# A change to a kernel

A Trainium2 kernel in raw Bass. Each change is traced through the code before it is run; then its result is given, and at the end why.

## The inputs

The reference program's inputs, by name, type and shape:

~~~text
x: float32 [3125, 64]
src: int32 [50000]
dst: int32 [50000]
edge_attr_64: float32 [50000, 64]
edge_type_8: int32 [50000]
edge_weight: float32 [50000]
L0_gnn_W1: float32 [128, 192]
L0_gnn_b1: float32 [128]
L0_gnn_W2: float32 [128, 384]
L0_gnn_b2: float32 [128]
L0_gnn_W3: float32 [64, 384]
L0_gnn_b3: float32 [64]
L1_gnn_W1: float32 [8, 64, 64]
L1_gnn_root1: float32 [64, 64]
L1_gnn_b1: float32 [64]
L1_gnn_W2: float32 [8, 64, 64]
L1_gnn_root2: float32 [64, 64]
L1_gnn_b2: float32 [64]
L2_gnn_W1: float32 [64, 64]
L2_gnn_b1: float32 [64]
L2_gnn_W2: float32 [64, 64]
L2_gnn_b2: float32 [64]
L3_gnn_W1_msg: float32 [128, 64]
L3_gnn_b1_msg: float32 [64]
L3_gnn_W1_app: float32 [128, 64]
L3_gnn_b1_app: float32 [64]
L3_gnn_W2_msg: float32 [128, 64]
L3_gnn_b2_msg: float32 [64]
L3_gnn_W2_app: float32 [128, 64]
L3_gnn_b2_app: float32 [64]
~~~

## The kernel

This version passes the check below. Parts that the changes do not touch are left out, as marked.

~~~python
from contextlib import ExitStack
import concourse.bass as bass
from concourse import mybir
FP32 = mybir.dt.float32
BF16 = mybir.dt.bfloat16
I32 = mybir.dt.int32
ALU = mybir.AluOpType
ACT = mybir.ActivationFunctionType
AX = mybir.AxisListType
P = 128
NODES = 3125
EDGES = 50000
F = 64
HID = 128
# ... lines 15 to 17 left out
NB = -(-NODES // P)
FULLB = NODES // P
LASTN = NODES - FULLB * P
ROWS = NB * P
COLS = EDGES // P
TAIL = EDGES - COLS * P
EC = COLS + 1
SENT = NB * P
GRP = 8
RING = 4
TILES = -(-((EDGES + NB * (P - 1)) // P + 1) // (GRP * RING)) * GRP * RING
ITERS = TILES // (GRP * RING)
GPP = TILES // GRP
# ... lines 31 to 36 left out
assert SSTEPS * 2 * SCOL == COLS
DCOL = 16
DSTEPS = TILES // (2 * DCOL)
assert DSTEPS * 2 * DCOL == TILES
# ... lines 41 to 51 stand in the diff
BANK = 512
NG = 5
GB = NB // NG
assert NG * GB == NB
# ... lines 56 to 60 left out
GATHERS = [n for n, q in enumerate(PASSES) if not q.get("dense")]
DENSE = [n for n, q in enumerate(PASSES) if q.get("dense")]
# ... lines 63 to 68 stand in the diff
    "tag3": dict(k=[HID], d=3 * F, d2=0),
    "rgcn1": dict(k=[F], d=TYPES * F, d2=F),
# ... lines 71 to 83 left out
def gnn_kernel(nc, a, out):
    ctx = ExitStack()
    with ctx:
        def sb(name, shape, dt=FP32):
            return ctx.enter_context(nc.sbuf_tensor(name, shape, dt))
        def sem(name):
            return ctx.enter_context(nc.semaphore(name))
# ... lines 91 to 94 left out
        adj = dram("adj", ((NB + 1) * P, ROWS))
        adj_n = dram("adj_n", ((NB + 1) * P, ROWS))
# ... lines 97 to 99 left out
        iota_f = sb("iota_f", [P, P])
        part_i = sb("part_i", [P, 1], I32)
        part_f = sb("part_f", [P, 1])
        ident = sb("ident", [P, P])
# ... lines 104 to 113 left out
        sel_ring = sb("sel_ring", [P, RING, GRP, P])
        flat_sel = sel_ring[:, :, :, :].rearrange("p s g c -> p (s g c)")
        work = flat_sel[:, 0:9 * TILES].rearrange("p (n c) -> p n c", n=9)
        blk_f, key_f = work[:, 0, :], work[:, 1, :]
# ... lines 118 to 126 stand in the diff
        adj_ring = big[:, :].rearrange("p (j c) -> p j c", j=NCH)
        slot_ring = sb("slot_ring", [P, 2, DCOL], I32)
        tot = sb("tot", [P, NB + 1])
        base = sb("base", [P, NB + 1])
# ... lines 131 to 134 left out
        blk64 = sb("blk64", [1, TILES], I32)
# ... lines 136 to 144 left out
        place_i = sb("place_i", [1, PATCHES], I32)
        row_src = sb("row_src", [P, TILES], I32)
        row_typed = sb("row_typed", [P, TILES], I32)
        loc_dst = sb("loc_dst", [P, TILES])
# ... lines 149 to 160 left out
        p_w, p_blk, p_id, p_iota, p_trash, p_tmp = (
            area[:, o + n * PATCHES:o + (n + 1) * PATCHES] for n in range(6))
        o = NB * TYPES * F
        p_src, p_loc, p_keep = (area[:, o + n * PATCHES:o + (n + 1) * PATCHES] for n in range(3))
        p_iota_i = p_tmp.bitcast(I32)
# ... lines 166 to 172 left out
        xf = nodes("xf", HID)
        agg = nodes("agg", HID)
        h1 = area[:, 0:NB * HID].rearrange("p (b d) -> p b d", b=NB)
        hop = area[:, NB * HID:2 * NB * HID].rearrange("p (b d) -> p b d", b=NB)
        part = area[:, 2 * NB * HID:3 * NB * HID].rearrange("p (b d) -> p b d", b=NB)
# ... lines 178 to 187 stand in the diff
        mean = sb("mean", [P, NB])
# ... lines 189 to 191 left out
        cnt = sb("cnt", [P, NB])
        has = sb("has", [P, NB])
        inv = [sb(f"inv{k}", [P, NB]) for k in range(2)]
# ... lines 195 to 208 left out
        b_msg = [sb(f"b_msg{k}", [P, F]) for k in range(2)]
# ... lines 210 to 216 stand in the diff
        MSG0 = 6 * BANK
        pool_steps = sem("pool_steps")
        sp_steps = sem("sp_steps")
        pe_steps = sem("pe_steps")
# ... lines 221 to 229 left out
        cleared_n = sem("cleared_n")
# ... lines 231 to 236 stand in the diff
        ranked = sem("ranked")
# ... lines 238 to 249 left out
        chosen_read = sem("chosen_read")
# ... lines 251 to 261 stand in the diff
        table_stored = sem("table_stored")
# ... lines 263 to 266 left out
        sel_ready = sem("sel_ready")
        summed = sem("summed")
        acc_done = sem("acc_done")
        acc_saved = sem("acc_saved")
# ... lines 271 to 295 left out
        block = ctx.enter_context(nc.Block())
        @block.sync
        def _(sp):
# ... lines 299 to 353 left out
            def load_chunks(table, c0):
                for c in range(MCH):
                    if c0 + c >= 2:
                        sp.wait_ge(chunk_used, c0 + c - 1)
# ... lines 358 to 368 left out
            sp.wait_ge(scattered[1], D_USED[1])
# ... lines 370 to 388 stand in the diff
                        sp.wait_ge(adj_used, b * NCH + (NB * NCH * n + j + 1))
                        sp.dma_start(adj_ring[:, j, :], matrix[bass.ds(b * P, P), j * CHB * P:(j + 1) * CHB * P])\
                            .then_inc(adj_in[j], 16)
            for n in range(ND):
# ... lines 393 to 400 stand in the diff
                sp.wait_ge(table_made, g + 1)
                staged = wide if PASSES[n].get("typed") else t64[:, :, :]
                sp.dma_start(tables[n].rearrange("(p b) d -> p (b d)", p=P), staged.rearrange("p b d -> p (b d)"))\
                    .then_inc(table_stored, 16)
# ... lines 405 to 412 stand in the diff
                            sp.wait_ge(summed, i * RING + (GPP * g + s + 1))
                            sp.dma_start(attr_ring[:, s, :, :],
                                         edge_table[:, bass.ds(i * (RING * GRP) + s * GRP, GRP), META:REC])\
# ... lines 416 to 421 left out
        def _(pool):
            nc.gpsimd.iota(iota_i[:, :], pattern=[[1, P]], base=0, channel_multiplier=0).then_inc(iota_made, 1)
            nc.gpsimd.iota(part_i[:, :], pattern=[[0, 1]], base=0, channel_multiplier=1).then_inc(iota_made, 1)
            nc.gpsimd.iota(tile0_i[:, :], pattern=[[P, TILES]], base=0, channel_multiplier=0).then_inc(iota_made, 1)
# ... lines 426 to 429 left out
            pool.wait_ge(filled_s, 16 * len(fill_parts(TILES)))
            with pool.Fori(0, SSTEPS) as i:
                for h in range(2):
                    pool.wait_ge(slots_ready, i * 2 + h + 1)
                    pool.wait_ge(attr_in[h], i * 16 + 16)
                    pool.sem_inc(pool_steps, 1)
# ... lines 436 to 443 left out
            with pool.Fori(0, DSTEPS) as i:
                for h in range(2):
                    pool.wait_ge(slots_ready, i * 2 + (2 * SSTEPS + 1 + h + 1))
                    pool.wait_ge(attr_in[h], i * 16 + (a0[h] + 16))
                    pool.sem_inc(pool_steps, 1)
                    for j in range(DCOL):
# ... lines 450 to 457 stand in the diff
                with pool.Fori(0, ITERS) as i:
                    for s in range(RING):
                        pool.wait_ge(idx_ready, i * RING + (g0 + s + 1))
                        pool.sem_inc(pool_steps, 1)
# ... lines 462 to 467 left out
        def _(pe):
# ... lines 469 to 493 left out
            choose([src_t, shift_t, loc_t, w_t])
# ... lines 495 to 513 stand in the diff
                q = PASSES[n]
                banks = -(-NB * (HID if q.get("dense") else F) // BANK)
                for k in range(banks):
                    last = nc.tensor.matmul(ps[:, k * BANK:(k + 1) * BANK], zeros[:, 0:P], zeros[:, :],
# ... lines 518 to 524 stand in the diff
                nc.tensor.matmul(ps[:, 0:1], zeros[:, 0:P], zeros[:, 0:1],
# ... lines 526 to 562 stand in the diff
                if n:
                    pe.wait_ge(acc_saved, n)
                zero_acc(n)
                with pe.Fori(0, NB) as b:
                    for j in range(NCH):
                        pe.wait_ge(adj_in[j], b * 16 + 16 * (NB * m + 1))
                        for k in range(CHB):
                            c = (j * CHB + k) * P
                            last = nc.tensor.matmul(ps[:, c:c + P], adj_ring[:, j, k * P:(k + 1) * P],
                                                    of[:, bass.ds(b, 1), :].rearrange("p a d -> p (a d)"),
                                                    start=False, stop=False, skip_group_check=True)
                        last.then_inc(adj_used, 1)
                close_pass()
            def sum_group(n, i, s):
# ... lines 577 to 585 stand in the diff
                    pe.wait_ge(att_relu, i * RING + (l0 + s + 1))
                else:
                    pe.wait_ge(gathered[s], i * (16 * GRP) + 16 * GRP * (ITERS * GATHERS.index(n) + 1))
                pe.wait_ge(sel_ready, i * RING + (g + s + 1))
# ... lines 590 to 593 left out
                last.then_inc(summed, 1)
            def turn_attr(l, i, s, first=False):
                n = NPASS - 2 + l
                pe.wait_ge(att_loaded[s], i * 16 + 16 * (ITERS * l + 1))
                if not first:
                    pe.wait_ge(att_ready, i * RING + (GPP * l + s))
                pe.sem_inc(pe_steps, 1)
# ... lines 601 to 612 left out
            def run_pass(n):
# ... lines 614 to 632 left out
                else:
                    m = GATHERS.index(n)
# ... lines 635 to 641 stand in the diff
                    steps(ITERS - 1, last=True)
                close_pass()
            def project(name, inputs, weights, bias=None, weights2=None):
# ... lines 645 to 647 left out
                for g in range(NG):
# ... lines 649 to 662 left out
                    for b in range(GB):
                        for c0, w, bi, dd in ((b * pitch, weights, bias, d), (SECOND0 + b * F, weights2, None, F)):
                            if w is None:
                                continue
                            for k, (wk, kd) in enumerate(zip(w, q["k"])):
                                last = nc.tensor.matmul(ps[:, c0:c0 + dd], xT[0:kd, k, b * P:(b + 1) * P], wk,
                                                        start=k == 0, stop=k + 1 == len(w) and bi is None,
                                                        skip_group_check=True)
                            if bi is not None:
                                last = nc.tensor.matmul(ps[:, c0:c0 + dd], ones[0:1, :], bi, start=False, stop=True,
                                                        skip_group_check=True)
# ... lines 674 to 710 left out
        def _(act):
            def make_records(i, h, waited, n=SCOL):
# ... lines 713 to 717 left out
                nc.scalar.copy(slot_ring[:, h, 0:n], slot_i[0][:, c]).then_inc(slots_ready, 1)
# ... lines 719 to 722 left out
            with act.Fori(1, SSTEPS) as i:
                for h in range(2):
# ... lines 725 to 749 stand in the diff
                    for u in range(2 * NCH):
# ... lines 751 to 757 stand in the diff
                    for k, kd in enumerate(q["k"]):
# ... lines 759 to 763 left out
                        nc.scalar.copy(xT[0:kd, k, :], ps[0:kd, TR0:TR0 + GB * P]).then_inc(turned_sb, 1)
# ... lines 765 to 767 left out
            def attr_out(l, i, s, first=False):
                act.wait_ge(att_turned, i * RING + (GPP * l + s + 1))
                if not first:
                    act.wait_ge(att_projected, i * RING + (GPP * l + s))
                nc.scalar.copy(attrT, ps[0:F, ATT0:ATT0 + GRP * P]).then_inc(att_ready, 1)
# ... lines 773 to 807 left out
        def _(dve):
            done = [0]
            def step(ins):
                ins.then_inc(dve_step, 1)
                done[0] += 1
                dve.wait_ge(dve_step, done[0])
            v = nc.vector
            v.memset(src_i[:, COLS:EC], SENT).then_inc(fill_made, 1)
            v.memset(dst_i[:, COLS:EC], SENT).then_inc(fill_made, 1)
            v.memset(typ_i[:, COLS:EC], 0).then_inc(fill_made, 1)
            v.memset(ew[:, COLS:EC], 0.0).then_inc(fill_made, 1)
# ... lines 819 to 830 left out
            step(v.tensor_copy(iota_f[:, :], iota_i[:, :]))
            step(v.tensor_copy(part_f[:, :], part_i[:, :]))
            v.tensor_copy(tile0_f[:, :], tile0_i[:, :])
# ... lines 834 to 840 stand in the diff
                    v.tensor_scalar(eq[:, bass.ds(b, 1), :].rearrange("p a c -> p (a c)"), blk_f[:, 0:n],
                                    iota_f[:, bass.ds(b, 1)], None, ALU.is_equal).then_inc(dve_step, 1)
                    dve.wait_ge(dve_step, b + (done[0] + 1))
                    row = eq[:, bass.ds(b, 1), :].rearrange("p a c -> p (a c)")
                    v.tensor_tensor_scan(cum[:, bass.ds(b, 1), :].rearrange("p a c -> p (a c)"), row, row, 0.0,
                                         ALU.add, ALU.bypass)
                done[0] += NB + 1
                dve.drain()
                v.tensor_copy(tot[:, :], cum[:, :, n - 1]).then_inc(totals_made, 1)
                dve.wait_ge(totals_summed, k + 1)
                step(v.tensor_scalar(padded_i[:, :], ps[:, BANK:BANK + NB + 1], float(P - 1), None, ALU.add))
                step(v.tensor_scalar(padded_i[:, :], padded_i[:, :], 7, 7, ALU.logical_shift_right,
                                     ALU.logical_shift_left))
                step(v.tensor_copy(padded_f[:, :], padded_i[:, :]))
                step(v.tensor_tensor_scan(start[:, :], padded_f[:, :], padded_f[:, :], 0.0, ALU.add, ALU.bypass))
                step(v.tensor_tensor(start[:, :], start[:, :], padded_f[:, :], ALU.subtract))
                step(v.scalar_tensor_tensor(base[:, :], ps[:, 0:NB + 1], -1.0, start[:, :], ALU.add, ALU.add))
                with dve.Fori(0, NB + 1) as b:
                    c = cum[:, bass.ds(b, 1), :].rearrange("p a c -> p (a c)")
                    v.scalar_tensor_tensor(c, c, base[:, bass.ds(b, 1)],
                                           eq[:, bass.ds(b, 1), :].rearrange("p a c -> p (a c)"),
                                           ALU.add, ALU.mult)
                dve.drain()
                step(v.tensor_reduce(blk_f[:, 0:n], cum.rearrange("p b c -> p c b"), AX.X, ALU.add))
                step(v.tensor_copy(slot_i[k][:, :], blk_f[:, 0:n]))
# ... lines 866 to 875 left out
            def rows_of(to):
                v.scalar_tensor_tensor(to, low_i[:, :], float(NB), blk_i[:, :], ALU.mult, ALU.add)
            def place_of(to, ids):
                step(v.tensor_scalar(to, blk_i[:, :], float(NB - 1), float(-P), ALU.min, ALU.mult))
# ... lines 880 to 886 stand in the diff
                v.tensor_copy(key_f[:, c * MT:(c + 1) * MT], chunk[c % 2][:, :, 1]).then_inc(chunk_used, 1)
# ... lines 888 to 894 stand in the diff
            v.engine_nop().then_inc(ranked, 1)
            with dve.Fori(0, DSTEPS) as i:
# ... lines 897 to 917 left out
            def banks(m):
# ... lines 919 to 957 left out
            v.engine_nop().then_inc(chosen_read, 1)
# ... lines 959 to 966 left out
            step(v.scalar_tensor_tensor(p_tmp[r], p_blk[r], float(P), p_tmp[r], ALU.mult, ALU.add))
            step(v.tensor_scalar(p_blk[r, 0:PATCHES - 1], p_keep[r, 1:PATCHES], -1.0, 1.0, ALU.mult, ALU.add))
            step(v.memset(p_blk[r, PATCHES - 1:PATCHES], 1.0))
# ... lines 970 to 1005 stand in the diff
            step(v.tensor_copy(xf[:, :, 0:F], x[:, :, :]))
            v.engine_nop().then_inc(hop_in, 1)
            def prepare(n, i, s):
                q = PASSES[n]
                g = GPP * GATHERS.index(n) + s
# ... lines 1011 to 1020 stand in the diff
                    prepare(n, 0, 0)
                    prepare(n, 0, 1)
                    def steps(i, last=False):
                        for s in range(RING):
# ... lines 1025 to 1027 left out
                            dve.wait_ge(gathered[s], i * (16 * GRP) + 16 * GRP * (ITERS * GATHERS.index(n) + 1))
                            dve.wait_ge(att_projected, i * RING + (GPP * l + s + 1))
# ... lines 1030 to 1032 left out
                    with dve.Fori(0, ITERS - 1) as i:
                        steps(i)
                    steps(ITERS - 1, last=True)
# ... lines 1036 to 1044 stand in the diff
                        for s in range(RING):
                            if not (last and s >= RING - 2):
                                ni, ns = (i, s + 2) if s + 2 < RING else (i + 1, s + 2 - RING)
# ... lines 1048 to 1058 stand in the diff
                dve.wait_ge(acc_done, n + 1)
            def sums(n):
                return ps[:, 0:NB * F].rearrange("p (b d) -> p b d", d=F)
            def dense_sums(c=0, d=F):
                return ps[:, 0:NB * HID].rearrange("p (b d) -> p b d", d=HID)[:, :, c:c + d]
            def drain_products(name, post):
# ... lines 1065 to 1067 left out
                for g in range(NG):
                    dve.wait_ge(product, q["index"] * NG + g + 1)
                    b = slice(g * GB, (g + 1) * GB)
                    first = ps[:, 0:GB * pitch].rearrange("p (b d) -> p b d", d=pitch)[:, :, 0:d]
                    second = ps[:, SECOND0:SECOND0 + GB * F].rearrange("p (b d) -> p b d", d=F)
                    post(b, first, second).then_inc(product_out, 1)
            def wide_of(t, n=F):
                return t.unsqueeze(2).to_broadcast([P, NB, n])
# ... lines 1076 to 1085 left out
            def signal(s):
                v.engine_nop().then_inc(s, 1)
# ... lines 1088 to 1099 left out
            def hyper(b, first, second):
                return v.tensor_copy(agg[:, b, 0:F], first[:, :, 0:F])
            def message(k):
                def post(b, first, second):
# ... lines 1104 to 1111 stand in the diff
                step(v.tensor_tensor(inv[k][:, :], inv[k][:, :], has[:, :], ALU.mult))
            v.engine_nop().then_inc(att_added, 1)
            def saved(n):
                dve.wait_ge(acc_saved, n)
            dve.wait_ge(acc_done, 1)
            v.tensor_copy(xf[:, :, F:HID], dense_sums()).then_inc(acc_saved, 1)
            saved(1)
            signal(hop_in)
            dve.wait_ge(acc_done, 2)
            v.tensor_copy(agg[:, :, 0:F], dense_sums(F)).then_inc(acc_saved, 1)
# ... lines 1122 to 1126 left out
            dve.wait_ge(acc_done, 3)
            v.tensor_copy(hop, dense_sums(0, HID)).then_inc(acc_saved, 1)
# ... lines 1129 to 1157 left out
            v.tensor_tensor(h64[:, :, :], sums(6), r64[:, :, :], ALU.add).then_inc(acc_saved, 1)
            dve.wait_ge(acc_saved, 7)
# ... lines 1160 to 1164 left out
            v.tensor_tensor(h64[:, :, :], sums(7), r64[:, :, :], ALU.add).then_inc(acc_saved, 1)
            dve.wait_ge(acc_saved, 8)
# ... lines 1167 to 1170 left out
            v.memset(agg[:, :, F + 1:HID], 0.0)
            drain_products("hyper1", hyper)
            dve.wait_ge(product_out, 6 * NG)
# ... lines 1174 to 1188 stand in the diff
                step(v.tensor_tensor(h64[:, :, :], h64[:, :, :], bias, ALU.add))
                if k == 0:
# ... lines 1191 to 1206 left out
            v.tensor_copy(agg[:, :, 0:F], sums(12)).then_inc(acc_saved, 1)
# ... lines 1208 to 1253 left out
~~~

## The check

Each version is built for the chip and then run in the instruction-level simulator with its race detector on. The run must end, and the outputs must be finite and agree with the reference within bounds. A version can fail by a data race, a semaphore race, a deadlock, NaN or inf, wrong values, a read of memory that it has not written, or a refusal by the build. The simulator fills memory that was never written with NaN and refuses most reads of bytes that still belong to an earlier tile.

## Change 1, to the kernel above

~~~diff
--- before.py
+++ after.py
@@ -41,11 +41,14 @@
 MCH = 8
 MT = TILES // MCH
 PST = 10
-PATCHES = -(-(TILES + NB * (NB - 1)) // PST) * PST
+PATCHES = -(-(TILES + NB * (NB - 1)) // (2 * PST)) * 2 * PST
 PSTEPS = PATCHES // PST
+PIN = 2 * PST
+POUT = [2 * PST, PST]
 PBANKS = 5
 CBANKS = 2
-assert PSTEPS <= 2 * GPP and PSTEPS - GPP == GPP - 2
+CSETS = [GPP, PSTEPS - GPP]
+assert CSETS[0] % 2 == CSETS[1] % 2 == 0 and CSETS[1] == GPP - 2
 PH = PATCHES // 2
 TK = 4
 TQ = TILES // TK
@@ -63,6 +66,7 @@
 ND = 6
 CHB = 5
 NCH = NB // CHB
+TB = 5
 PROJ = {
     "tag1": dict(k=[HID, F], d=HID, d2=0),
     "tag2": dict(k=[HID, HID, HID], d=HID, d2=0),
@@ -118,9 +122,6 @@
         blk_i, low_i = work[:, 2, :].bitcast(I32), work[:, 3, :].bitcast(I32)
         src_s, dst_s, w_s, typ_s, bsrc_real = (work[:, k, :] for k in range(4, 9))
         blk2_f = work[:, 1, :]
-        to_ring = flat_sel[:, 0:PST * P].rearrange("p (j c) -> p j c", j=PST)
-        from_ring = flat_sel[:, PST * P:2 * PST * P].rearrange("p (j c) -> p j c", j=PST)
-        patch_ring = flat_sel[:, 2 * PST * P:3 * PST * P].rearrange("p (j c) -> p j c", j=PST)
         big = sb("big", [P, NCH * CHB * P])
         msg_ring = big[:, 0:RING * GRP * F].rearrange("p (s c) -> p s c", s=RING)
         rec_ring = big[:, 0:2 * DCOL * REC].rearrange("p (h c r) -> p h c r", h=2, c=DCOL)
@@ -178,10 +179,14 @@
         t64 = nodes("t64", F)
         r64 = nodes("r64", F)
         h64 = nodes("h64", F)
+        def slots_of(t, n):
+            return t[:, 0:n * P].rearrange("p (j c) -> p j c", j=n)
         flat_agg = agg[:, :, :].rearrange("p b d -> p (b d)")
-        cto_ring = flat_agg[:, 0:PST * P].rearrange("p (j c) -> p j c", j=PST)
-        cfrom_ring = flat_agg[:, PST * P:2 * PST * P].rearrange("p (j c) -> p j c", j=PST)
-        cpatch_ring = xf[:, :, :].rearrange("p b d -> p (b d)")[:, 0:PST * P].rearrange("p (j c) -> p j c", j=PST)
+        flat_xf = xf[:, :, :].rearrange("p b d -> p (b d)")
+        flat_t64 = t64[:, :, :].rearrange("p b d -> p (b d)")
+        to_rings = [slots_of(big[:, :], PIN), slots_of(flat_agg, PIN)]
+        from_rings = [slots_of(flat_sel, PIN), slots_of(flat_xf, PIN)]
+        patch_rings = [slots_of(flat_agg, POUT[0]), slots_of(flat_t64, POUT[1])]
         SUB = [range(0, 3), range(3, CHB)]
         turned_ring = area[:, 0:2 * 3 * P].rearrange("p (u c) -> p u c", u=2)
         xT = sb("xT", [P, 3, GB * P])
@@ -210,7 +215,6 @@
         b_app = [sb(f"b_app{k}", [P, F]) for k in range(2)]
         b_hyp = [sb(f"b_hyp{k}", [P, F]) for k in range(2)]
         ps = ctx.enter_context(nc.psum_tensor("ps", [P, 8 * BANK], FP32))
-        CNT0 = 4 * BANK
         TR0 = 5 * BANK
         SECOND0 = 7 * BANK
         ATT0 = 4 * BANK
@@ -231,6 +235,7 @@
         ct_turned = sem("ct_turned")
         ct_ready = sem("ct_ready")
         ct_used = sem("ct_used")
+        row_saved = sem("row_saved")
         dve_step = sem("dve_step")
         totals_made = sem("totals_made")
         totals_summed = sem("totals_summed")
@@ -251,11 +256,12 @@
         patches_ready = sem("patches_ready")
         to_near = sem("to_near")
         to_ready = sem("to_ready")
+        from_made = sem("from_made")
         from_ready = sem("from_ready")
         patch_made = sem("patch_made")
         patch_summed = sem("patch_summed")
         ring_cleared = sem("ring_cleared")
-        patch_stored = [sem(f"patch_stored{j}") for j in range(PST)]
+        patch_stored = [[sem(f"patch_stored{k}_{j}") for j in range(POUT[k])] for k in range(2)]
         adj_in = [sem(f"adj_in{j}") for j in range(NCH)]
         adj_used = sem("adj_used")
         hop_in = sem("hop_in")
@@ -370,19 +376,23 @@
             load_chunks(edge_table, MCH)
             sp.wait_ge(patches_ready, 1)
             sp.wait_ge(cleared, 16 * 4 * SSTEPS)
-            def store_patches(matrix, ring, i, g0):
+            def store_patches(k, matrix, i, c0):
                 _, at = nc.values_load_multi_w_load_instructions(
-                    place_i[0:1, bass.ds(i * PST + g0 % PSTEPS * PST, PST)], engines=[mybir.EngineType.SP], min_val=0,
-                    max_val=NB * P * ROWS + PST * P, skip_runtime_bounds_check_because="made from block numbers")
+                    place_i[0:1, bass.ds(i * (2 * PST) + c0, PST)], engines=[mybir.EngineType.SP], min_val=0,
+                    max_val=NB * P * ROWS + 2 * PST * P, skip_runtime_bounds_check_because="made from block numbers")
                 for j in range(PST):
-                    sp.wait_ge(patch_summed, i * PST + (g0 * PST + j + 1))
+                    slot = (c0 + j) % POUT[k]
+                    sp.wait_ge(patch_summed, i * (2 * PST) + (k * PATCHES + c0 + j + 1))
                     sp.sem_inc(sp_steps, 1)
                     sp.dma_start(bass.AP(tensor=matrix.tensor, offset=at[j], ap=[[ROWS, P], [1, P]]),
-                                 ring[:, j, :]).then_inc(patch_stored[j], 16)
-            with sp.Fori(0, PSTEPS) as i:
-                store_patches(adj, patch_ring, i, 0)
-            for j in range(PST):
-                sp.wait_ge(patch_stored[j], 16 * PSTEPS)
+                                 patch_rings[k][:, slot, :]).then_inc(patch_stored[k][slot], 16)
+            def all_stored(k):
+                for stored in patch_stored[k]:
+                    sp.wait_ge(stored, 16 * (PATCHES // POUT[k]))
+            with sp.Fori(0, PSTEPS // 2) as i:
+                for h in range(2):
+                    store_patches(0, adj, i, h * PST)
+            all_stored(0)
             def load_matrix(n, matrix):
                 with sp.Fori(0, NB) as b:
                     for j in range(NCH):
@@ -393,8 +403,7 @@
                 load_matrix(n, adj)
             for g, n in enumerate(GATHERS):
                 if g == 2:
-                    for j in range(PST):
-                        sp.wait_ge(patch_stored[j], 2 * 16 * PSTEPS)
+                    all_stored(1)
                     sp.wait_ge(acc_done, GATHERS[1] + 1)
                     for k in range(ND, len(DENSE)):
                         load_matrix(k, adj_n)
@@ -405,8 +414,9 @@
                 if PASSES[n].get("typed"):
                     if g == 0:
                         sp.wait_ge(cleared_n, 16 * 4 * DSTEPS)
-                    with sp.Fori(0, GPP if g == 0 else PSTEPS - GPP) as i:
-                        store_patches(adj_n, cpatch_ring, i, PSTEPS + GPP * g)
+                    with sp.Fori(0, CSETS[g] // 2) as i:
+                        for h in range(2):
+                            store_patches(1, adj_n, i, (g * CSETS[0] + h) * PST)
                 if PASSES[n].get("attr"):
                     with sp.Fori(0, ITERS) as i:
                         for s in range(RING):
@@ -450,8 +460,15 @@
                         put(records_d, h, j)
             nc.gpsimd.iota(p_iota_i, pattern=[[1, PATCHES]], base=0, channel_multiplier=0).then_inc(iota_made, 1)
             pool.wait_ge(iota_made, 5)
-            nc.gpsimd.iota(p_iota_i, pattern=[[0, PSTEPS], [P, PST]], base=NB * P * ROWS, channel_multiplier=0)\
+            nc.gpsimd.iota(p_iota_i, pattern=[[0, PSTEPS // 2], [P, 2 * PST]], base=NB * P * ROWS, channel_multiplier=0)\
                 .then_inc(iota_made, 1)
+            pool.wait_ge(patches_ready, 1)
+            with pool.Fori(0, PSTEPS // 2) as i:
+                for h in range(2):
+                    t = from_rings[0][:, h * PST:(h + 1) * PST, :]
+                    pool.wait_ge(from_made, i * 2 + h + 1)
+                    nc.gpsimd.tensor_tensor(t, t, p_w[:, bass.ds(i * (2 * PST) + h * PST, PST)].unsqueeze(2)
+                                            .to_broadcast([P, PST, P]), ALU.mult).then_inc(from_ready, 1)
             for g, n in enumerate(GATHERS):
                 pool.wait_ge(table_stored, 16 * (g + 1))
                 g0 = GPP * g
@@ -495,19 +512,21 @@
             pe.wait_ge(chosen_read, 1)
             choose([tile_t, None])
             pe.wait_ge(patches_ready, 1)
-            def patches(to, fr, i, g0, bank0, banks, first=False):
+            def patches(k, i, w, c0, bank0, banks, first=False):
+                pe.wait_ge(to_ready, i * (w // PST) + (k * PSTEPS + c0 // PST + 1))
+                pe.wait_ge(from_ready, i * (w // PST) + (k * PSTEPS + c0 // PST + 1))
                 for j in range(PST):
-                    n = g0 * PST + j + 1
-                    pe.wait_ge(to_ready, i * PST + n)
-                    pe.wait_ge(from_ready, i * PST + n)
                     if not (first and j < banks):
-                        pe.wait_ge(patch_summed, i * PST + (n - banks))
-                    c = (bank0 + j % banks) * BANK
-                    nc.tensor.matmul(ps[:, c:c + P], to[:, j, :], fr[:, j, :], start=True, stop=True,
-                                     skip_group_check=True).then_inc(patch_made, 1)
-            patches(to_ring, from_ring, 0, 0, 0, PBANKS, first=True)
-            with pe.Fori(1, PSTEPS) as i:
-                patches(to_ring, from_ring, i, 0, 0, PBANKS)
+                        pe.wait_ge(patch_summed, i * w + (k * PATCHES + c0 + j + 1 - banks))
+                    b0 = (bank0 + j % banks) * BANK
+                    slot = (c0 + j) % PIN
+                    nc.tensor.matmul(ps[:, b0:b0 + P], to_rings[k][:, slot, :], from_rings[k][:, slot, :],
+                                     start=True, stop=True, skip_group_check=True).then_inc(patch_made, 1)
+            patches(0, 0, 2 * PST, 0, 0, PBANKS, first=True)
+            patches(0, 0, 2 * PST, PST, 0, PBANKS)
+            with pe.Fori(1, PSTEPS // 2) as i:
+                for h in range(2):
+                    patches(0, i, 2 * PST, h * PST, 0, PBANKS)
             pe.wait_ge(patch_summed, PATCHES)
             pe.wait_ge(weights_in, 16 * N_WEIGHTS)
             def zero_acc(n):
@@ -518,7 +537,7 @@
                                             start=True, stop=False, skip_group_check=True)
                 last.then_inc(acc_zeroed, 1)
                 if n == 0:
-                    for free, m in ((summed, RING), (adj_used, NCH), (ct_used, 2)):
+                    for free, m in ((summed, RING), (adj_used, NCH), (ct_used, 2), (ct_ready, 2)):
                         nc.tensor.matmul(ps[:, 0:1], zeros[:, 0:P], zeros[:, 0:1],
                                          start=False, stop=False, skip_group_check=True).then_inc(free, m)
             def close_pass():
@@ -526,37 +545,41 @@
                                  start=False, stop=False, skip_group_check=True).then_inc(acc_done, 1)
             def turned_pass(n, of):
                 m = DENSE.index(n)
-                t0 = 2 * NCH * NB * ((m - ND) // 2)
+                r0 = NB * ((m - ND) // 2)
                 pe.wait_ge(hop_in, m + 1)
                 pe.wait_ge(acc_saved, n)
-                zero_acc(n)
-                with pe.Fori(0, NB) as b:
-                    for u in range(2 * NCH + 1):
-                        if u < 2 * NCH:
-                            j, sub = u // 2, SUB[u % 2]
-                            if u % 2 == 0:
-                                pe.wait_ge(adj_in[j], b * 16 + 16 * (NB * m + 1))
-                            if not (t0 == 0 and u == 0):
-                                pe.wait_ge(ct_ready, b * (2 * NCH) + (t0 + u))
-                            else:
-                                pe.wait_ge(ct_ready, b * (2 * NCH))
-                            pe.sem_inc(pe_steps, 1)
-                            for q, k in enumerate(sub):
-                                last = nc.tensor.transpose(ps[:, 7 * BANK + q * P:7 * BANK + (q + 1) * P],
-                                                           adj_ring[:, j, k * P:(k + 1) * P], ident[:, :])
-                            last.then_inc(ct_turned, 1)
-                        if u:
-                            j, sub = (u - 1) // 2, SUB[(u - 1) % 2]
-                            pe.wait_ge(ct_ready, b * (2 * NCH) + (t0 + u))
-                            for q, k in enumerate(sub):
-                                last = nc.tensor.matmul(ps[:, bass.ds(b * P, P)],
-                                                        turned_ring[:, (u - 1) % 2, q * P:(q + 1) * P],
-                                                        of[:, j * CHB + k, :],
-                                                        start=False, stop=False, skip_group_check=True)
-                            last.then_inc(ct_used, 1)
-                            if (u - 1) % 2:
-                                pe.sem_inc(adj_used, 1)
-                close_pass()
+                def turn(i, k, u):
+                    j, sub = u // 2, SUB[u % 2]
+                    before = (r0 + k) * 2 * NCH + u
+                    if u % 2 == 0:
+                        pe.wait_ge(adj_in[j], i * (16 * TB) + 16 * (NB * m + k + 1))
+                    pe.wait_ge(ct_ready, i * (TB * 2 * NCH) + (before + 1))
+                    pe.sem_inc(pe_steps, 1)
+                    for q, c in enumerate(sub):
+                        last = nc.tensor.transpose(ps[:, (TB + u % 2) * BANK + q * P:(TB + u % 2) * BANK + (q + 1) * P],
+                                                   adj_ring[:, j, c * P:(c + 1) * P], ident[:, :])
+                    last.then_inc(ct_turned, 1)
+                def multiply(i, k, u):
+                    j, sub = u // 2, SUB[u % 2]
+                    if u == 0:
+                        pe.wait_ge(row_saved, i * TB + (r0 + k + 1))
+                    pe.wait_ge(ct_ready, i * (TB * 2 * NCH) + ((r0 + k) * 2 * NCH + u + 3))
+                    for q, c in enumerate(sub):
+                        last = nc.tensor.matmul(ps[:, k * BANK:k * BANK + P], turned_ring[:, u % 2, q * P:(q + 1) * P],
+                                                of[:, j * CHB + c, :], start=u == 0 and q == 0,
+                                                stop=u + 1 == 2 * NCH and q + 1 == len(sub), skip_group_check=True)
+                    last.then_inc(ct_used, 1)
+                    if u % 2:
+                        pe.sem_inc(adj_used, 1)
+                with pe.Fori(0, NB // TB) as i:
+                    turn(i, 0, 0)
+                    for k in range(TB):
+                        for u in range(2 * NCH):
+                            nk, nu = (k, u + 1) if u + 1 < 2 * NCH else (k + 1, 0)
+                            if nk < TB:
+                                turn(i, nk, nu)
+                            multiply(i, k, u)
+                pe.sem_inc(acc_done, 1)
             def dense_pass(n, of):
                 m = DENSE.index(n)
                 pe.wait_ge(hop_in, m + 1)
@@ -577,9 +600,8 @@
                 q = PASSES[n]
                 d = F
                 g = GPP * GATHERS.index(n)
-                offsets = blk64
                 _, at = nc.values_load_multi_w_load_instructions(
-                    offsets[0:1, bass.ds(i * (RING * GRP) + s * GRP, GRP)], engines=[mybir.EngineType.PE],
+                    blk64[0:1, bass.ds(i * (RING * GRP) + s * GRP, GRP)], engines=[mybir.EngineType.PE],
                     min_val=0, max_val=(NB - 1) * d, skip_runtime_bounds_check_because="blocks are 0..24")
                 if q.get("attr"):
                     l0 = GPP * (n - (NPASS - 2))
@@ -635,7 +657,7 @@
                     def steps(i, last=False):
                         for s in range(RING):
                             if not (last and m == 1 and s >= RING - 2):
-                                patches(cto_ring, cfrom_ring, i * RING, PSTEPS + GPP * m + s, 4, CBANKS)
+                                patches(1, i, RING * PST, (GPP * m + s) * PST, 4, CBANKS)
                             sum_group(n, i, s)
                     with pe.Fori(0, ITERS - 1) as i:
                         steps(i)
@@ -725,25 +747,25 @@
                     make_records(i, h, i * (16 * SCOL))
             make_records(SSTEPS, 0, 16 * SCOL * SSTEPS, n=1)
             act.wait_ge(patches_ready, 1)
-            def select_to(to, i, g0, first=False):
-                half = PST // 2
+            def select_to(k, i, w, c0, first=False):
+                h = c0 // PST % 2
+                if not first:
+                    act.wait_ge(patch_made, i * w + (k * PATCHES + c0 - PST))
+                for j in range(PST):
+                    nc.scalar.activation(to_rings[k][:, h * PST + j, :], iota_f[:, :], ACT.Abs,
+                                         bias=p_loc[:, bass.ds(i * w + (c0 + j), 1)]).then_inc(to_near, 1)
+                act.wait_ge(to_near, i * w + (k * PATCHES + c0 + PST))
+                t = to_rings[k][:, h * PST:(h + 1) * PST, :]
+                nc.scalar.activation(t, t, ACT.Relu, bias=1.0, scale=-1.0).then_inc(to_ready, 1)
+            for h in range(2):
+                select_to(0, 0, 2 * PST, h * PST, first=True)
+            with act.Fori(1, PSTEPS // 2) as i:
                 for h in range(2):
-                    for j in range(h * half, (h + 1) * half):
-                        if not first:
-                            act.wait_ge(patch_made, i * PST + (g0 * PST + j + 1 - PST))
-                        nc.scalar.activation(to[:, j, :], iota_f[:, :], ACT.Abs,
-                                             bias=p_loc[:, bass.ds(i * PST + (g0 % PSTEPS * PST + j), 1)])\
-                            .then_inc(to_near, 1)
-                    for j in range(h * half, (h + 1) * half):
-                        act.wait_ge(to_near, i * PST + (g0 * PST + j + 1))
-                        nc.scalar.activation(to[:, j, :], to[:, j, :], ACT.Relu, bias=1.0, scale=-1.0)\
-                            .then_inc(to_ready, 1)
-            select_to(to_ring, 0, 0, first=True)
-            with act.Fori(1, PSTEPS) as i:
-                select_to(to_ring, i, 0)
+                    select_to(0, i, 2 * PST, h * PST)
             def count_pass(m):
-                with act.Fori(0, GPP if m == 0 else PSTEPS - GPP) as i:
-                    select_to(cto_ring, i, PSTEPS + GPP * m)
+                with act.Fori(0, CSETS[m] // 2) as i:
+                    for h in range(2):
+                        select_to(1, i, 2 * PST, (m * CSETS[0] + h) * PST)
             def turned_out(m):
                 t0 = 2 * NCH * NB * m
                 with act.Fori(0, NB) as b:
@@ -751,7 +773,7 @@
                         act.wait_ge(ct_turned, b * (2 * NCH) + (t0 + u + 1))
                         act.wait_ge(ct_used, b * (2 * NCH) + (t0 + u + 1))
                         n = len(SUB[u % 2]) * P
-                        nc.scalar.copy(turned_ring[:, u % 2, 0:n], ps[:, 7 * BANK:7 * BANK + n]).then_inc(ct_ready, 1)
+                        nc.scalar.copy(turned_ring[:, u % 2, 0:n], ps[:, (TB + u % 2) * BANK:(TB + u % 2) * BANK + n]).then_inc(ct_ready, 1)
             def turn_out(name):
                 q = PROJ[name]
                 for g in range(NG):
@@ -834,7 +856,7 @@
             v.tensor_scalar(ident[:, :], iota_f[:, :], part_f[:, 0:1], None, ALU.is_equal)
             v.tensor_scalar(below[:, :], iota_f[:, :], part_f[:, 0:1], None, ALU.is_gt).then_inc(consts_made, 1)
             dve.wait_ge(edges_in, 16 * N_EDGE_LOADS)
-            def rank(k, n, b0):
+            def rank(k, n):
                 eq = eq_all[:, 0:(NB + 1) * n].rearrange("p (b c) -> p b c", c=n)
                 cum = cum_all[:, 0:(NB + 1) * n].rearrange("p (b c) -> p b c", c=n)
                 with dve.Fori(0, NB + 1) as b:
@@ -880,7 +902,7 @@
                 step(v.tensor_tensor(to, ids, to, ALU.add))
             split_ids(src_i[:, :], EC)
             step(v.tensor_copy(blk_f[:, 0:EC], blk_i[:, 0:EC]))
-            rank(0, EC, 0)
+            rank(0, EC)
             v.engine_nop().then_inc(ranked, 1)
             for c in range(MCH):
                 dve.wait_ge(chunk_in[c % 2], 16 * (c // 2 + 1))
@@ -888,7 +910,7 @@
             dve.wait_ge(chunk_used, MCH)
             split_ids(key_f)
             step(v.tensor_copy(blk_f, blk_i))
-            rank(1, TILES, 0)
+            rank(1, TILES)
             v.tensor_scalar(low_i, slot_i[1][:, :], P - 1, None, ALU.bitwise_and)
             step(v.tensor_scalar(blk_i, slot_i[1][:, :], 7, None, ALU.logical_shift_right))
             step(v.scalar_tensor_tensor(slot_i[1][:, :], low_i, float(TILES_D), blk_i, ALU.mult, ALU.add))
@@ -970,36 +992,38 @@
             step(v.scalar_tensor_tensor(p_blk[r], p_id[r], 0.0, p_blk[r], ALU.is_lt, ALU.mult))
             step(v.tensor_tensor(p_tmp[r], p_tmp[r], p_blk[r], ALU.mult))
             step(v.tensor_tensor(place_i[:, :], p_tmp[r], p_trash[r], ALU.add))
-            step(v.memset(patch_ring, 0.0))
+            step(v.memset(patch_rings[0], 0.0))
             v.engine_nop().then_inc(patches_ready, 1)
-            def select_from(to, i, j, g0, weighted=True):
-                c = bass.ds(i * PST + (g0 % PSTEPS * PST + j), 1)
-                if weighted:
-                    last = v.tensor_scalar(to[:, j, :], iota_f[:, :], p_src[:, c], p_w[:, c], ALU.is_equal, ALU.mult)
-                else:
-                    last = v.tensor_scalar(to[:, j, :], iota_f[:, :], p_src[:, c], None, ALU.is_equal)
-                last.then_inc(from_ready, 1)
-            def join_patch(ring, i, j, g0, bank, first=False):
-                n = g0 * PST + j
-                dve.wait_ge(patch_made, i * PST + (n + 1))
-                if not first:
-                    dve.wait_ge(patch_stored[j], i * 16 + 16 * g0)
-                if not (first and j == 0):
-                    dve.wait_ge(patch_summed, i * PST + n)
-                v.scalar_tensor_tensor(ring[:, j, :], ring[:, (j - 1) % PST, :],
-                                       p_keep[:, bass.ds(i * PST + (g0 % PSTEPS * PST + j), 1)],
-                                       ps[:, bank * BANK:bank * BANK + P], ALU.mult, ALU.add).then_inc(patch_summed, 1)
-            for j in range(PST):
-                select_from(from_ring, 0, j, 0)
-            for j in range(PST):
-                join_patch(patch_ring, 0, j, 0, j % PBANKS, first=True)
-                select_from(from_ring, 1, j, 0)
-            with dve.Fori(1, PSTEPS - 1) as i:
+            iota_set = iota_f[:, :].unsqueeze(1).to_broadcast([P, PST, P])
+            def select_from(k, i, w, c0):
+                h = c0 // PST % 2
+                places = p_src[:, bass.ds(i * w + c0, PST)].unsqueeze(2).to_broadcast([P, PST, P])
+                v.tensor_tensor(from_rings[k][:, h * PST:(h + 1) * PST, :], iota_set, places, ALU.is_equal)\
+                    .then_inc(from_made if k == 0 else from_ready, 1)
+            def join_patches(k, i, w, c0, bank0, banks, first=False):
                 for j in range(PST):
-                    join_patch(patch_ring, i, j, 0, j % PBANKS)
-                    select_from(from_ring, i, j, 1)
-            for j in range(PST):
-                join_patch(patch_ring, PSTEPS - 1, j, 0, j % PBANKS)
+                    n = k * PATCHES + c0 + j
+                    slot = (c0 + j) % POUT[k]
+                    dve.wait_ge(patch_made, i * w + (n + 1))
+                    if not first:
+                        dve.wait_ge(patch_stored[k][slot], i * (16 * w // POUT[k]) + 16 * ((c0 + j) // POUT[k]))
+                    if not (first and n == 0):
+                        dve.wait_ge(patch_summed, i * w + n)
+                    b0 = (bank0 + j % banks) * BANK
+                    v.scalar_tensor_tensor(patch_rings[k][:, slot, :], patch_rings[k][:, (slot - 1) % POUT[k], :],
+                                           p_keep[:, bass.ds(i * w + (c0 + j), 1)], ps[:, b0:b0 + P],
+                                           ALU.mult, ALU.add).then_inc(patch_summed, 1)
+            for h in range(2):
+                select_from(0, 0, 2 * PST, h * PST)
+            for h in range(2):
+                join_patches(0, 0, 2 * PST, h * PST, 0, PBANKS, first=True)
+                select_from(0, 1, 2 * PST, h * PST)
+            with dve.Fori(1, PSTEPS // 2 - 1) as i:
+                for h in range(2):
+                    join_patches(0, i, 2 * PST, h * PST, 0, PBANKS)
+                    select_from(0, i, 2 * PST, (h + 2) * PST)
+            for h in range(2):
+                join_patches(0, PSTEPS // 2 - 1, 2 * PST, h * PST, 0, PBANKS)
             dve.wait_ge(patch_summed, PATCHES)
             dve.wait_ge(x_in, 32)
             step(v.memset(xf[:, :, F:HID], 0.0))
@@ -1011,10 +1035,9 @@
                 c0 = i * (RING * GRP) + s * GRP
                 dve.wait_ge(summed, i * RING + (g + 1))
                 v.tensor_copy(idx_ring[:, s, :], index_of(q)[:, bass.ds(c0, GRP)]).then_inc(idx_ready, 1)
-                for j in range(GRP):
-                    c = bass.ds(c0 + j, 1)
-                    last = v.tensor_scalar(sel_ring[:, s, j, :], iota_f[:, :], loc_dst[:, c], None, ALU.is_equal)
-                last.then_inc(sel_ready, 1)
+                places = loc_dst[:, bass.ds(c0, GRP)].unsqueeze(2).to_broadcast([P, GRP, P])
+                v.tensor_tensor(sel_ring[:, s, :, :], iota_f[:, :].unsqueeze(1).to_broadcast([P, GRP, P]), places,
+                                ALU.is_equal).then_inc(sel_ready, 1)
             def run_pass(n):
                 if PASSES[n].get("attr"):
                     l = n - (NPASS - 2)
@@ -1036,9 +1059,10 @@
                 else:
                     m = GATHERS.index(n)
                     if m == 0:
-                        step(v.memset(cpatch_ring, 0.0))
-                        for j in range(PST):
-                            select_from(cfrom_ring, 0, j, PSTEPS, weighted=False)
+                        dve.wait_ge(cleared_n, 16 * 4 * DSTEPS)
+                        step(v.memset(patch_rings[1], 0.0))
+                        for h in range(2):
+                            select_from(1, 0, 2 * PST, h * PST)
                     prepare(n, 0, 0)
                     prepare(n, 0, 1)
                     def steps(i, last=False):
@@ -1048,11 +1072,10 @@
                                 prepare(n, ni, ns)
                             if last and m == 1 and s >= RING - 2:
                                 continue
-                            g0 = PSTEPS + GPP * m + s
-                            for j in range(PST):
-                                join_patch(cpatch_ring, i * RING, j, g0, 4 + j % CBANKS)
-                                if not (last and m == 1 and s == RING - 3):
-                                    select_from(cfrom_ring, i * RING, j, g0 + 1, weighted=False)
+                            c0 = (GPP * m + s) * PST
+                            join_patches(1, i, RING * PST, c0, 4, CBANKS)
+                            if not (last and m == 1):
+                                select_from(1, i, RING * PST, c0 + 2 * PST)
                     with dve.Fori(0, ITERS - 1) as i:
                         steps(i)
                     steps(ITERS - 1, last=True)
@@ -1104,8 +1127,8 @@
                     v.tensor_tensor(t64[:, b, :], first[:, :, 0:F], along(b_msg[k]), ALU.add)
                     return v.tensor_tensor(r64[:, b, :], first[:, :, F:HID], along(b_app[k]), ALU.add)
                 return post
-            def inverse_degree(k):
-                step(v.tensor_copy(cnt[:, :], dense_sums(F, 1).rearrange("p b d -> p (b d)")))
+            def inverse_degree(k, counts):
+                step(v.tensor_copy(cnt[:, :], counts))
                 v.tensor_scalar(has[:, :], cnt[:, :], 1.0, None, ALU.min)
                 step(v.tensor_scalar(inv[k][:, :], cnt[:, :], 1.0, None, ALU.max))
                 step(v.reciprocal(inv[k][:, :], inv[k][:, :]))
@@ -1174,15 +1197,23 @@
             signal(hop_in)
             for k in range(2):
                 n = 8 + 2 * k
+                if k == 0:
+                    v.engine_nop().then_inc(row_saved, TB)
+                with dve.Fori(0, NB // TB) as i:
+                    for b in range(TB):
+                        dve.wait_ge(ct_used, i * (2 * NCH * TB) + (2 * NCH * (NB * k + b + 1) + 2))
+                        v.tensor_copy(xf[:, bass.ds(i * TB + b, 1), :].rearrange("p a d -> p (a d)"),
+                                      ps[:, b * BANK:b * BANK + P]).then_inc(row_saved, 1)
+                dve.wait_ge(row_saved, TB + NB * (k + 1))
+                if k == 0:
+                    inverse_degree(0, xf[:, :, F])
                 dve.wait_ge(acc_done, n + 1)
-                if k == 0:
-                    inverse_degree(0)
-                v.tensor_tensor(agg[:, :, 0:F], dense_sums(), wide_of(inv[0][:, :]), ALU.mult).then_inc(acc_saved, 1)
+                v.tensor_tensor(agg[:, :, 0:F], xf[:, :, 0:F], wide_of(inv[0][:, :]), ALU.mult).then_inc(acc_saved, 1)
                 saved(n + 1)
                 signal(hop_in)
                 dve.wait_ge(acc_done, n + 2)
                 if k == 0:
-                    inverse_degree(1)
+                    inverse_degree(1, dense_sums(F, 1).rearrange("p b d -> p (b d)"))
                 v.tensor_tensor(h64[:, :, :], dense_sums(), wide_of(inv[1][:, :]), ALU.mult).then_inc(acc_saved, 1)
                 saved(n + 2)
                 bias = b_hyp[k][:, :].unsqueeze(1).to_broadcast([P, NB, F])
~~~

### Trace

1. Hunks in order.
- Constants: `PATCHES` rounded to 2·PST, `PIN`=20, `POUT`=[20,10], `CSETS`, `TB`=5.
- Rings move: `to_rings` = `big`, `agg`; `from_rings` = `flat_sel`, `xf`; `patch_rings` = `agg`, `t64`. `CNT0` removed.
- New semaphores `row_saved`, `from_made`, 30 `patch_stored`.
- SP: `store_patches` in half-steps, `all_stored`.
- Pool: trash iota over 20 columns; new multiply of `from_rings[0]` by `p_w`.
- PE: `patches` waits per set; `ct_ready` primed with 2; `turned_pass` uses banks 0-4 for rows, 5-6 for transposes; `acc_done` by `pe.sem_inc`.
- ACT: `select_to` per set; `turned_out` reads banks 5/6.
- DVE: broadcast `select_from` and `prepare`; `join_patches`; memset of `patch_rings[1]`; rows copied to `xf`.

2. Numbers. NB=25. (50000+3175)//128+1=416=13·32, so TILES=416, ITERS=13, GPP=52. 416+600=1016, so PATCHES=1020 before and after. PSTEPS=102, CSETS=[52,50], the assert holds. `big` has 3200 columns, `agg` and `xf` 3200, `t64` 1600, `flat_sel` 4096; the rings need 2560 or 1280. All fit, with no new allocation.

3. Set 0, ACT against PE. `wait_ge(patch_made, i*w + c0 - PST)`: at i=1, h=0 this is 10, so the matmuls on slots 0-9 are done; h=1 gives 20; i=50, h=1 gives 1010. PE waits `to_ready` at i·2+c0//10+1, one increment per set. The counts agree, ending at 102.

4. Set 0, from ring. DVE writes a half and raises `from_made`; Pool waits i·2+h+1, multiplies in SBUF, raises `from_ready`. DVE rewrites half h only after `join_patches` waited `patch_made` for the tenth patch of that set, which follows PE's wait on `from_ready`. Selects number 2+2+2·49=102, as Pool's 51·2 need. `tensor_tensor` on GpSimd has SBUF operands only. `p_w` is covered by `pool.wait_ge(patches_ready, 1)`.

5. Set 0, joins and stores. Slot s at trip i waits `patch_stored[0][s]` ≥ 16·i; the peeled last call gives 50·16+0=800. SP stores each slot 51 times, `all_stored(0)` waits 16·51=816. Bank j%5 is reused after `patch_summed` ≥ n+1−5. `load_matrix` overwrites `big` only after `all_stored(0)`, which follows every matmul on `to_rings[0]`. `sp.wait_ge` on earlier users of `big` (`scattered[1]`) precedes `load_chunks`; the link from there to `patches_ready` lies in lines left out. In-flight trash stores now use 20 distinct column offsets for 20 slots.

6. `patch_rings[0]` sits in `agg`. Who writes `agg` next, and do the last stores still read it? `v.tensor_copy(agg[:, :, 0:F], dense_sums(F))` follows `acc_done` 2, which follows `adj_in`, which follows `all_stored(0)`: ordered. Lines 1003-1005 show only `dve.wait_ge(patch_summed, PATCHES)`, `dve.wait_ge(x_in, 32)` and `memset(xf[:, :, F:HID])` before it. No printed early write to `agg` exists.

7. Set 1, counts. PE waits `to_ready` at 4i+102+52m+s+1. ACT makes 52+50 sets. Its wait at the first set is `patch_made` ≥ 1010, then 1020, already met. DVE selects: 2 at first, 52 in m=0, 12·4=48 in m=1, 102 in all. Joins are 52+50. The store wait is i·64+16·(c0//10): 0 at the first set, 16·52 at m=1, i=0; SP stores each slot 102 times, `all_stored(1)` waits 16·102. PE's first wait `patch_summed` ≥ 1020+1−2 is met. No cycle appears: SP stores 52 sets in g=0, and DVE's joins in that pass need only those.

8. `from_rings[1]` is `xf`, where the old `cpatch_ring` was, and `to_rings[1]` widens to 2560 columns of `agg`, the span the two old rings covered together. The select two sets ahead overwrites the half just joined, behind `patch_made`.

9. `patch_rings[1]` moves to `t64`. Is `t64` live in the typed passes? SP stages `wide if PASSES[n].get("typed") else t64`, so the tables of g=0 and g=1 do not come from `t64`. The new `dve.wait_ge(cleared_n, 16*4*DSTEPS)` stands before the memset, which orders it after the clearing DMAs counted on `cleared_n`.

10. The end of that ring. `message(k).post` writes `t64[:, b, :]` for the non-typed table of g=2. Are the last patch stores out of `t64` complete by then? In SP's loop `all_stored(1)` stands at the top of g==2, before `sp.wait_ge(table_made, g+1)`. It orders SP's later DMAs, not DVE. `load_matrix(k, adj_n)` follows it, after `acc_done` ≥ GATHERS[1]+1. The DVE text gives `sums(6)` and `sums(7)` as the two gather passes, so GATHERS[0:2]=[6,7]; passes 8-11 are the dense ones on `adj_n`, and `sums(12)` is the first attr pass. `acc_done` 9 onward needs `adj_in`, hence `all_stored(1)`. If `message` runs after pass 11, the write is ordered through that chain. The table for pass 12 is stored after `load_matrix` in SP order, and `drain_products("hyper1", hyper)` writes `agg` only. The call of `message(0)` lies in lines left out (1191-1206 follow the hyper loop body). Between passes 6 and 7 the printed lines use `h64` and `r64`, not `t64`.

11. `xf` as row buffer. The first copy waits `ct_used` ≥ 10·(b+1)+2: primed 2 plus ten multiplies per row. At k=1, i=4, b=4: 200+10·30+2=502=2+500. `row_saved` is primed 5; PE waits i·5+r0+k+1, which for global row g is g+1, so the copy of row g−5 from the same bank is done. The final wait 5+25(k+1) fences the reads of `xf`. All 128 columns that the copy reads are written: `start` is set at u=0, q=0, and each row owns a bank.

12. Transposes. With t the global unit, `turn` waits `ct_ready` ≥ t+1, meaning t−1 copies, so copy t−2 of the same bank is done. `multiply` waits t+3, meaning copy t. ACT's copy t waits `ct_turned` ≥ t+1 and `ct_used` ≥ t+1, meaning multiply t−2 freed the ring half. Within a trip PE issues turn t+1 before multiply t; turn t+1 needs copy t−1, which needs multiply t−3, long issued. Banks 5/6 hold at most 384 columns. `adj_in` counts i·80+16(25m+k+1), as before.

13. A possible cycle at u=9: `turn(i, k+1, 0)` waits `adj_in[0]` for the next row, which SP loads after `adj_used` for chunk 0, raised at u=1. It is available.

14. `pe.sem_inc(acc_done, 1)` replaces `close_pass`. The Trainium skill, PSUM — Partial Sum Buffer, states that a sequencer increment is not a completion signal. DVE, however, takes its data from `ct_used`, attached to the matmuls, and waits on all rows before `acc_done`. The next dense pass zeroes banks 0-6 after `acc_saved` n+1, which follows the last copies; ACT's last read of bank 6 precedes the last multiply. `pe.sem_inc(adj_used, 1)` releases `adj_ring`, whose readers are transposes already confirmed by `ct_ready`. SP's only printed `acc_done` wait precedes these passes.

15. Removed `zero_acc(n)`: `acc_zeroed` gets two fewer increments. Waits on it are not printed; an attr pass counting by n would hang. The deciding lines are left out.

16. Forecast. Every printed count closes and no certain fault is found. Remaining risks: unseen `acc_zeroed` waits, the unattached `acc_done` increment, unseen writers of `t64`. The riskiest new access is the copy from `ps[:, b*BANK:...]` into `xf`, closed by `dve.wait_ge(ct_used, ...)` and `pe.wait_ge(row_saved, ...)`. A pass is expected.

Verdict before the run: it passes the check (chance of passing: 62 in 100).

### Result

The version passed the check.

## Why change 1 passed

A near version failed with a data race:

~~~text
PsumBankConflict: PSUM bank conflict (core 0): DVE READ(ps) and the earlier PE WRITE(ps) both use PSUM bank 0, partitions 0-31, and nothing orders them: the earlier instruction is PE instruction #7390 and engine DVE is only synchronized with PE instructions through #7382.
Prior Instruction I-5256 :  PE Matmult out=[dt.float32@ps_set:[[4096, 128], [1, 128]]] in=[dt.float32@agg_set+3072:[[3200, 128], [1, 128]], dt.float32@area_set+512:[[16500, 128], [1, 128]]] start_tensor_calc=False stop_tensor_calc=True tile_size=(128, 128) tile_position=(0, 0)  update:S[ct_used]++1
[cut]
~~~

From that version to this one:

~~~diff
--- before.py
+++ after.py
@@ -236,5 +236,4 @@
         ct_ready = sem("ct_ready")
         ct_used = sem("ct_used")
-        row_summed = sem("row_summed")
         row_saved = sem("row_saved")
         dve_step = sem("dve_step")
@@ -573,6 +572,4 @@
                     if u % 2:
                         pe.sem_inc(adj_used, 1)
-                    if u + 1 == 2 * NCH:
-                        pe.sem_inc(row_summed, 1)
                 with pe.Fori(0, NB // TB) as i:
                     turn(i, 0, 0)
@@ -1205,5 +1202,5 @@
                 with dve.Fori(0, NB // TB) as i:
                     for b in range(TB):
-                        dve.wait_ge(row_summed, i * TB + (NB * k + b + 1))
+                        dve.wait_ge(ct_used, i * (2 * NCH * TB) + (2 * NCH * (NB * k + b + 1) + 2))
                         v.tensor_copy(xf[:, bass.ds(i * TB + b, 1), :].rearrange("p a d -> p (a d)"),
                                       ps[:, b * BANK:b * BANK + P]).then_inc(row_saved, 1)
~~~

The riskiest place is the new DVE copy of a finished row from `ps[:, b * BANK:b * BANK + P]` into `xf`. It holds through `dve.wait_ge(ct_used, i * (2 * NCH * TB) + (2 * NCH * (NB * k + b + 1) + 2))`. `ct_used` starts at 2 and is raised by `last.then_inc(ct_used, 1)` on the matmul itself, ten times a row. Row 0 waits for 12, the last row for 502.

The near version waited on `row_summed`, raised by `pe.sem_inc(row_summed, 1)` after the row's last matmul. The Trainium skill, PSUM — Partial Sum Buffer, states that a sequencer-only increment can fire while earlier matmuls are in flight, so the increment belongs on the producing instruction; it also states that two engines on one bank and quadrant collide.

The message agrees: DVE reads bank 0 synchronized only through #7382, while the write is #7390. I-5256 has `stop_tensor_calc=True`, `update:S[ct_used]++1` and operand `agg_set+3072` = 24·128, the row's last matmul. The DVE read is cut from the message, but the repair changes only the wait of this copy and the repaired version passes, so the read is this copy.

The remaining `pe.sem_inc(acc_done, 1)` is covered: DVE has already waited on `ct_used` for all rows. On the chip: not run.

The trace in hindsight. Step 11 decided it (12 for row 0, 502 last), with step 14 giving the rule.

Step 3 is false in "i=50, h=1 gives 1010": 50·20+10−10 is 1000, the count that frees slots 10-19 of trip 49; the ordering it argues holds. Steps 8 and 12 hold on recount: the two old rings spanned 2·1280=2560, and turn t+1 waits for t+2, meaning t copies, through copy t−1. 

Steps 5, 6, 10 and 15 rested on left-out lines; step 10 inferred GATHERS[0:2]=[6,7]. The pass settles, for the simulator, the `acc_zeroed` waits, the writers of `t64` and the unattached `acc_done`.

To carry over. When a change lets DVE read a PSUM bank inside a running PE loop, check that the awaited semaphore is raised by `then_inc` on the last matmul into that bank, on a later one or on a drain, not by `pe.sem_inc` alone, and recount the target including any priming. A bare `pe.sem_inc` is safe as a completion signal only where an attached increment that was waited on, or a drain before it, already covers the data.
